# A change to a kernel

A Trainium2 kernel in Tile for eight cores. Each change is traced through the code before it is run; then its result is given, and at the end why.

## The inputs

From the reference program:

~~~python
kernel_name = 'mk_flamingo_gated_d1_seqx_r8_923132'
~~~

The reference program's inputs, by name, type and shape, before any split over the cores:

~~~text
x: bfloat16 [32, 64, 512]
ctx_4096: bfloat16 [32, 64, 512]
mask_1x1xSxS2_ff0: bfloat16 [1, 1, 64, 64]
g_xattn: bfloat16 [1]
g_ffn: bfloat16 [1]
L0_xattn_Wq: bfloat16 [4096, 512]
L0_xattn_Wk: bfloat16 [1024, 512]
L0_xattn_Wv: bfloat16 [1024, 512]
L0_xattn_Wo: bfloat16 [512, 4096]
L0_xattn_q_norm_w: bfloat16 [128]
L0_xattn_k_norm_w: bfloat16 [128]
L0_ffn_gate_w: bfloat16 [16, 512]
L0_ffn_w_gate_up: bfloat16 [16, 256, 512]
L0_ffn_w_down: bfloat16 [16, 512, 128]
L0_ffn_shared_w_gate_up: bfloat16 [1024, 512]
L0_ffn_shared_w_down: bfloat16 [512, 512]
~~~

## The kernel

This version passes the check below.

~~~python
from concourse import mybir
from concourse.masks import make_identity
import concourse.bass as bass
from concourse.libnrt import ArmIdentity
from concourse.kernels.custom_comms.operand import get_peer_info
BF = mybir.dt.bfloat16
F32 = mybir.dt.float32
FH = mybir.dt.float16
ALU = mybir.AluOpType
ACT = mybir.ActivationFunctionType
AX = mybir.AxisListType
PSUM = bass.MemoryType.PSUM
def input_shard_spec():
    C = ("core_a", "core_b", "hbm")
    return {
        "x": (C, None, None),
        "ctx_4096": (C, None, None),
        "L0_xattn_Wq": (C, None),
        "L0_xattn_Wv": (C, None),
        "L0_xattn_Wo": (None, C),
        "L0_ffn_w_gate_up": (C, None, None),
        "L0_ffn_w_down": (C, None, None),
        "L0_ffn_shared_w_gate_up": (C, None),
        "L0_ffn_shared_w_down": (C, None),
    }
def kernel(tc, ins, outs):
    nc = tc.nc
    out = outs[0]
    x, ctx = ins["x"], ins["ctx_4096"]
    Wq, Wk, Wv, Wo = (ins["L0_xattn_" + n] for n in ("Wq", "Wk", "Wv", "Wo"))
    GU, DN = ins["L0_ffn_w_gate_up"], ins["L0_ffn_w_down"]
    SGU, SD, GW = ins["L0_ffn_shared_w_gate_up"], ins["L0_ffn_shared_w_down"], ins["L0_ffn_gate_w"]
    mask = ins["mask_1x1xSxS2_ff0"]
    groups = [list(range(8))]
    NG = 8
    with (
        tc.sbuf_pool(name="per", bufs=1) as per,
        tc.sbuf_pool(name="wk", bufs=2) as wk,
        tc.tile_pool(name="psA", bufs=2, space=PSUM) as psA,
        tc.tile_pool(name="psB", bufs=1, space=PSUM) as psB,
    ):
        early_cm = tc.sbuf_pool(name="early", bufs=1)
        early = early_cm.__enter__()
        ctx_n = early.tile([128, 2, 512], BF, name="ctx_n")
        x_n = per.tile([128, 2, 512], BF, name="x_n")
        wq_n = early.tile([128, 4, 512], BF, name="wq_n")
        wk_n = early.tile([128, 8, 512], BF, name="wk_n")
        wv_n = early.tile([128, 512], BF, name="wv_n")
        wo_n = early.tile([128, 4, 512], BF, name="wo_n")
        gu_n = early.tile([128, 4, 512], BF, name="gu_n")
        dn_n = early.tile([128, 2, 4, 128], BF, name="dn_n")
        sgu_n = early.tile([128, 512], BF, name="sgu_n")
        sd_n = early.tile([64, 512], BF, name="sd_n")
        gw_n = early.tile([16, 512], BF, name="gw_n")
        maskt = per.tile([128, 64], BF, name="maskt")
        nw = per.tile([128, 2], BF, name="nw")
        gts = per.tile([128, 2], BF, name="gts")
        ctx_r = ctx[:, :, :].rearrange("(t b) s d -> (b s) t d", b=2)
        x_r = x[:, :, :].rearrange("(t b) s d -> (b s) t d", b=2)
        wk_r = Wk[:, :].rearrange("(a p) f -> p a f", p=128)
        nc.sync.dma_start(out=wq_n[:], in_=Wq[:, :].rearrange("(a p) f -> p a f", p=128))
        nc.scalar.dma_start(out=x_n[:], in_=x_r)
        nc.sync.dma_start(out=ctx_n[:], in_=ctx_r)
        nc.sync.dma_start(out=wk_n[:, 0:4, :], in_=wk_r[:, 0:4, :])
        with nc.allow_non_contiguous_dma(reason="tiny"):
            nc.sync.dma_start(out=nw[:, 0:1], in_=ins["L0_xattn_q_norm_w"][:].unsqueeze(1))
            nc.sync.dma_start(out=nw[:, 1:2], in_=ins["L0_xattn_k_norm_w"][:].unsqueeze(1))
        ET = mybir.EngineType
        order_cm = tc.manual_schedule(engines={ET.PE, ET.Activation, ET.DVE, ET.Pool})
        order_cm.__enter__()
        ident = per.tile([128, 128], BF, name="ident")
        make_identity(nc, ident[:])
        ones1 = per.tile([128, 1], BF, name="ones1")
        nc.vector.memset(ones1[:], 1.0)
        mhalf = per.tile([128, 8], F32, name="mhalf")
        nc.vector.memset(mhalf[:], -0.5)
        identh = per.tile([128, 128], FH, name="identh")
        nc.vector.tensor_copy(out=identh[:], in_=ident[:])
        iota = per.tile([128, 16], F32, name="iota")
        nc.gpsimd.iota(iota[:], [[1, 16]], base=0, channel_multiplier=0, allow_small_or_imprecise_dtypes=True)
        ptz = [per.tile([128, 2, 4, 128], FH, name=f"ptz{i}") for i in range(2)]
        rot = [0]
        inatt = []
        def big(shape, dt, name):
            if inatt:
                rot[0] = (rot[0] + 1) % 4 if inatt[0] else 2 + (rot[0] + 1) % 2
                if rot[0] < 2:
                    return psB.tile(shape, dt, name=name, tag=f"acc{rot[0]}")
                return psB.tile(shape, dt, name=name, tag="op", bufs=2)
            rot[0] = (rot[0] + 1) % 6
            if rot[0] < 2:
                return psA.tile(shape, dt, name=name, tag="big")
            if rot[0] < 4:
                return psB.tile(shape, dt, name=name, tag="op", bufs=2)
            return psB.tile(shape, dt, name=name, tag=("sp", "pt")[rot[0] - 4])
        def evac(out_ap, in_ap, eng):
            if eng == "v":
                return nc.vector.tensor_copy(out=out_ap, in_=in_ap)
            return nc.scalar.copy(out=out_ap, in_=in_ap)
        def tr4(dst, src, eng, dt=BF, rows=128):
            ps = big([128, 4, rows], dt, "ps_tr")
            for kb in range(4):
                nc.tensor.transpose(ps[:, kb, :], src[:, kb * 128:(kb + 1) * 128], (ident if dt == BF else identh)[0:rows, 0:rows])
            return evac(dst, ps[:], eng)
        def tr8(T, col, srcs, eng, dt=BF):
            ps = big([128, 2, 4, 128], dt, "ps_tr")
            for a in range(2):
                for kb in range(4):
                    nc.tensor.transpose(ps[:, a, kb, :], srcs[a][:, kb * 128:(kb + 1) * 128], (ident if dt == BF else identh)[:])
            return evac(T[:, :, col:col + 256].rearrange("p k (a f) -> p a k f", f=128), ps[:], eng)
        wq_t = [early.tile([128, 4, 256], BF, name=f"wq_t{h}") for h in range(2)]
        wo_t = [early.tile([128, 2, 512], BF, name=f"wo_t{h}") for h in range(2)]
        wv_t = early.tile([128, 4, 128], BF, name="wv_t")
        gu_t = per.tile([128, 4, 512], BF, name="gu_t")
        m_t = per.tile([128, 1792], BF, name="m_t")
        wq_all = [per.tile([128, 8, 4, 256], BF, name=f"wq_all{h}") for h in range(2)]
        wo_all = [per.tile([128, 8, 2, 512], BF, name=f"wo_all{h}") for h in range(2)]
        wkT = early.tile([128, 4, 1024], BF, name="wkT")
        wvT = early.tile([128, 8, 4, 128], BF, name="wvT")
        ctxT = early.tile([128, 4, 256], BF, name="ctxT")
        xT = per.tile([128, 4, 256], FH, name="xT")
        gT = per.tile([128, 4, 16], BF, name="gT")
        def gather(cc, dst, src, sem):
            return cc.remote_dma_broadcast_einops(dst, src, remote_sem=sem, repeat="R p f -> S p R f")
        def prep_wq(h):
            for a in range(2):
                g = tr4(wq_t[h][:, :, a * 128:(a + 1) * 128], wq_n[:, 2 * h + a, :], "vs"[a])
            return g
        def prep_wo(h):
            for j in range(2):
                ps = big([128, 4, 128], BF, "ps_wo")
                for a in range(4):
                    nc.tensor.transpose(ps[:, a, :], wo_n[:, a, (2 * h + j) * 128:(2 * h + j + 1) * 128], ident[:])
                g = evac(wo_t[h][:, j, :], ps[:].rearrange("p a f -> p (a f)"), "vs"[j])
            return g
        def after(load, dep):
            tc.add_manual_dep(load.ins, dep.ins.name, mybir.DependencyInfo(mybir.DependencyClass.Sync, mybir.DependencyReason.DATA), reason="dma queue order")
        cc_cm = tc.collective(replica_groups=groups, shared_outs=[wq_all[0][:], wq_all[1][:], wo_all[0][:], wo_all[1][:], wvT[:]], sems=5)
        cc = cc_cm.__enter__()
        def send(i, dst, src):
            inc = gather(cc, dst, src, cc.sems[i])
            cc.wait_inc(cc.sems[i], inc, acquire=[dst])
        def send_wq(h):
            send((0, 2)[h], wq_all[h][:].rearrange("p r k f -> p r (k f)"), wq_t[h][:].rearrange("p k f -> p (k f)"))
        def send_wo(h):
            send(3 + h, wo_all[h][:].rearrange("p r h f -> p r (h f)"), wo_t[h][:].rearrange("p h f -> p (h f)"))
        prep_wq(0)
        send_wq(0)
        for i in range(2):
            nc.gpsimd.memset(ptz[i][:], 0.0)
        def ln_stats(src):
            st = wk.tile([128, 6], F32, name="st")
            mv = wk.tile([128, 2], F32, name="mv")
            rs = wk.tile([128, 1], F32, name="rs")
            nc.vector.bn_stats(out=st[:], in_=src)
            nc.vector.bn_aggr(out=mv[:], in_=st[:])
            nc.vector.tensor_scalar(out=rs[:], in0=mv[:, 1:2], scalar1=1e-5, scalar2=None, op0=ALU.add)
            nc.gpsimd.tensor_tensor(out=rs[:], in0=rs[:], in1=mhalf[:, 0:1], op=ALU.pow)
            return mv, rs
        def ln_apply(src, dst, mvrs):
            mv, rs = mvrs
            return nc.vector.tensor_scalar(out=dst, in0=src, scalar1=mv[:, 0:1], scalar2=rs[:], op0=ALU.subtract, op1=ALU.mult)
        def ln_lo(src, hi_part, mvrs, lo):
            mv, rs = mvrs
            f = wk.tile([128, 512], F32, name="lnf")
            nb = wk.tile([128, 1], F32, name="nb")
            nc.vector.tensor_scalar(out=nb[:], in0=mv[:, 0:1], scalar1=rs[:], scalar2=-1.0, op0=ALU.mult, op1=ALU.mult)
            nc.scalar.activation(out=f[:], in_=src, func=ACT.Identity, scale=rs[:], bias=nb[:])
            nc.gpsimd.tensor_tensor(out=lo, in0=f[:], in1=hi_part, op=ALU.subtract)
        xh = per.tile([128, 2, 512], FH, name="xh")
        wqk = per.tile([128, 1], F32, name="wqk")
        kT = per.tile([128, 8, 256], FH, name="kT")
        v_sb = per.tile([128, 2, 1024], FH, name="v_sb")
        kh = early.tile([128, 2, 1024], FH, name="kh")
        ksq = early.tile([128, 512], F32, name="ksq")
        kss = early.tile([128, 2, 8], F32, name="kss")
        kps = {}
        def k_mm(half, t):
            hs = slice(half * 512, half * 512 + 512)
            kp = psB.tile([128, 512], F32, name="kp", tag=f"acc{t}")
            for kb in range(4):
                nc.tensor.matmul(kp[:], ctxT[:, kb, t * 128:(t + 1) * 128], wkT[:, kb, hs], start=kb == 0, stop=kb == 3)
            kps[half, t] = kp
        def k_sq2(half):
            for t in range(2):
                for g in range(4):
                    nc.scalar.activation(out=ksq[:, g * 128:(g + 1) * 128], in_=kps[half, t][:, g * 128:(g + 1) * 128], func=ACT.Square, accum_out=kss[:, t, half * 4 + g:half * 4 + g + 1])
            ks = kss[:, :, half * 4:half * 4 + 4]
            nc.vector.tensor_scalar(out=ks, in0=ks, scalar1=1.0 / 128, scalar2=1e-5, op0=ALU.mult, op1=ALU.add)
            nc.gpsimd.tensor_tensor(out=ks, in0=ks, in1=mhalf[:].rearrange("p (t g) -> p t g", t=2), op=ALU.pow)
        def k_sq(half, t):
            kp = kps[half, t]
            for g in range(4):
                nc.scalar.activation(out=ksq[:, g * 128:(g + 1) * 128], in_=kp[:, g * 128:(g + 1) * 128], func=ACT.Square, accum_out=kss[:, t, half * 4 + g:half * 4 + g + 1])
            gs = slice(half * 4, half * 4 + 4)
            nc.vector.tensor_scalar(out=kss[:, t, gs], in0=kss[:, t, gs], scalar1=1.0 / 128, scalar2=1e-5, op0=ALU.mult, op1=ALU.add)
            nc.gpsimd.tensor_tensor(out=kss[:, t, gs], in0=kss[:, t, gs], in1=mhalf[:, 0:4], op=ALU.pow)
        def k_norm(half, t):
            hs = slice(half * 512, half * 512 + 512)
            gs = slice(half * 4, half * 4 + 4)
            return nc.vector.tensor_tensor(
                out=kh[:, t, hs].rearrange("p (g f) -> p g f", f=128),
                in0=kps[half, t][:].rearrange("p (g f) -> p g f", f=128),
                in1=kss[:, t, gs].unsqueeze(2).broadcast_to([128, 4, 128]), op=ALU.mult)
        def k_tr(half, t, name="ps_k"):
            gs = slice(half * 4, half * 4 + 4)
            ps = big([128, 4, 128], FH, name)
            for g in range(4):
                nc.tensor.transpose(ps[:, g, :], kh[:, t, (half * 4 + g) * 128:(half * 4 + g + 1) * 128], identh[:])
            nc.vector.tensor_scalar(out=kT[:, gs, t * 128:(t + 1) * 128], in0=ps[:], scalar1=wqk[:], scalar2=None, op0=ALU.mult)
        mvrs = [ln_stats(x_n[:, t, :]) for t in range(2)]
        tr8(ctxT, 0, [ctx_n[:, 0, :], ctx_n[:, 1, :]], "s")
        prep_wq(1)
        gate = tr8(wkT, 0, [wk_n[:, 0, :], wk_n[:, 1, :]], "s")
        for t in range(2):
            ln_apply(x_n[:, t, :], xh[:, t, :], mvrs[t])
        tr8(wkT, 256, [wk_n[:, 2, :], wk_n[:, 3, :]], "v")
        mask2 = mask[:, :, :, :].rearrange("a b q k -> (a b q) k")
        with nc.allow_non_contiguous_dma(reason="tiny"):
            for d in (
                nc.sync.dma_start(out=wk_n[:, 4:8, :], in_=wk_r[:, 4:8, :]),
                nc.sync.dma_start(out=wv_n[:], in_=Wv[:, :]),
                nc.sync.dma_start(out=wo_n[:], in_=Wo[:, :].rearrange("(a p) f -> p a f", p=128)),
                nc.sync.dma_start(out=maskt[0:64, :], in_=mask2),
                nc.sync.dma_start(out=maskt[64:128, :], in_=mask2),
                nc.sync.dma_start(out=gts[:, 0:1], in_=ins["g_xattn"][:].unsqueeze(0).broadcast_to([128, 1])),
                nc.sync.dma_start(out=gts[:, 1:2], in_=ins["g_ffn"][:].unsqueeze(0).broadcast_to([128, 1])),
            ):
                after(d, gate)
        tr8(xT, 0, [xh[:, 0, :], xh[:, 1, :]], "v", dt=FH)
        k_mm(0, 0)
        k_mm(0, 1)
        k_sq2(0)
        k_norm(0, 0)
        k_norm(0, 1)
        nc.vector.tensor_tensor(out=wqk[:], in0=nw[:, 0:1], in1=nw[:, 1:2], op=ALU.mult)
        def warm(n):
            junk = psB.tile([128, 512], F32, name="junk", tag="sp")
            for _ in range(n):
                nc.tensor.matmul(junk[:], ctxT[:, 0, 0:128], ctxT[:, 0:2, :].rearrange("p k f -> p (k f)"), start=True, stop=True)
        warm(2)
        def late_loads(dep):
            for d in (
                nc.sync.dma_start(out=gu_n[:], in_=GU[:, :, :].rearrange("e (a p) f -> p (e a) f", p=128)),
                nc.sync.dma_start(out=dn_n[:], in_=DN[:, :, :].rearrange("e (a p) f -> p e a f", p=128)),
                nc.sync.dma_start(out=sgu_n[:], in_=SGU[:, :]),
                nc.sync.dma_start(out=sd_n[:], in_=SD[:, :]),
                nc.sync.dma_start(out=gw_n[:], in_=GW[:, :]),
            ):
                after(d, dep)
        def ffn_gu(a, eng):
            tr8(gu_t, a * 256, [gu_n[:, 2 * a, :], gu_n[:, 2 * a + 1, :]], eng)
        def ffn_dn(eng):
            ps = big([128, 8, 128], BF, "ps_dn")
            for e in range(2):
                for a in range(4):
                    nc.tensor.transpose(ps[:, e * 4 + a, :], dn_n[:, e, a, :], ident[:])
            evac(m_t[:, 768:1792].rearrange("p (a f) -> p a f", a=8), ps[:], eng)
        def v_proj(half, t, eng):
            hs = slice(half * 512, half * 512 + 512)
            vp = big([128, 512], F32, "vp")
            for kb in range(4):
                nc.tensor.matmul(vp[:].rearrange("p (r f) -> p r f", r=4), ctxT[:, kb, t * 128:(t + 1) * 128], wvT[:, half * 4:half * 4 + 4, kb, :], start=kb == 0, stop=kb == 3)
            evac(v_sb[:, t, hs], vp[:], eng)
        oT = per.tile([128, 32, 256], FH, name="oT")
        acc = {}
        st_ = [dict() for _ in range(NG)]
        def hi(i):
            return i // 4, 2 * (i % 4)
        def q_mm(i, hp):
            half, s0 = hi(i)
            qp = psA.tile([128, 2, 256], F32, name="qp", tag="big")
            for j in range(2):
                for kb in range(4):
                    nc.tensor.matmul(qp[:, j, :], wq_all[half][:, s0 + hp, kb, j * 128:(j + 1) * 128], xT[:, kb, :], start=kb == 0, stop=kb == 3)
            st_[i]["qp", hp] = qp
        def q_ev(i, hp):
            d = st_[i]
            if hp == 0:
                d["q"] = wk.tile([128, 4, 4, 64], FH, name="q_sb")
                d["q2"] = wk.tile([128, 4, 4, 64], BF, name="q2")
            qv = d["qp", hp][:].rearrange("p j (b s) -> p j b s", s=64)
            qo = d["q"][:, :, hp * 2:hp * 2 + 2, :].rearrange("p b j s -> p j b s")
            return (nc.vector.tensor_copy if hp else nc.scalar.copy)(out=qo, in_=qv)
        def q_sq(i, hp):
            d = st_[i]
            nc.scalar.activation(out=d["q2"][:, :, hp * 2:hp * 2 + 2, :], in_=d["q"][:, :, hp * 2:hp * 2 + 2, :], func=ACT.Square)
        def s_mm(i):
            d = st_[i]
            _, s0 = hi(i)
            d["ssq"] = ssq = psB.tile([128, 8], F32, name="ssq", tag="pt")
            d["sp"] = sp = psB.tile([128, 8, 64], F32, name="sp", tag="sp")
            for hp in range(2):
                for b in range(4):
                    n = hp * 4 + b
                    nc.tensor.matmul(ssq[:, n:n + 1], d["q2"][:, b, hp * 2:hp * 2 + 2, :].rearrange("p j s -> p (j s)"), ones1[:], start=True, stop=True)
            for hp in range(2):
                for b in range(4):
                    n = hp * 4 + b
                    nc.tensor.matmul(sp[:, n, :], d["q"][:, b, hp * 2:hp * 2 + 2, :].rearrange("p j s -> p (j s)"), kT[:, s0 + hp, b * 64:(b + 1) * 64], start=True, stop=True)
        def bsl(t):
            return slice(0, 4) if t is None else slice(2 * t, 2 * t + 2)
        def hb(ap):
            return ap.rearrange("p (h b) -> p h b", b=4)
        def hbk(ap):
            return ap.rearrange("p (h b) k -> p h b k", b=4)
        def c_tiles(i):
            d = st_[i]
            if "rq" not in d:
                d["rq"] = wk.tile([128, 8], F32, name="rq")
                d["t1"] = wk.tile([128, 8, 64], F32, name="t1")
                d["nm"] = wk.tile([128, 8], F32, name="nm")
                d["ex"] = wk.tile([128, 8, 64], FH, name="ex")
                d["sm"] = wk.tile([128, 8], F32, name="sm")
                d["pr"] = wk.tile([128, 8, 64], FH, name="pr")
            return d
        def c_rq(i, t=None):
            d = c_tiles(i)
            rq, bs = hb(d["rq"][:])[:, :, bsl(t)], bsl(t)
            nc.vector.tensor_scalar(out=rq, in0=hb(d["ssq"][:])[:, :, bs], scalar1=128e-5, scalar2=None, op0=ALU.add)
            nc.gpsimd.tensor_tensor(out=rq, in0=rq, in1=hb(mhalf[:])[:, :, bs], op=ALU.pow)
        def bc(ap, t):
            return hb(ap)[:, :, bsl(t)].unsqueeze(3).broadcast_to([128, 2, 4 if t is None else 2, 64])
        def c_t1(i, t=None):
            d = c_tiles(i)
            t1 = hbk(d["t1"][:])[:, :, bsl(t)]
            nc.vector.tensor_tensor(out=t1, in0=hbk(d["sp"][:])[:, :, bsl(t)], in1=bc(d["rq"][:], t), op=ALU.mult)
            nc.gpsimd.tensor_tensor(out=t1, in0=t1, in1=maskt[:].unsqueeze(1).unsqueeze(1).broadcast_to([128, 2, 4 if t is None else 2, 64]), op=ALU.add)
        def c_max(i, t=None):
            d = c_tiles(i)
            nc.vector.tensor_reduce(out=hb(d["nm"][:])[:, :, bsl(t)], in_=hbk(d["t1"][:])[:, :, bsl(t)], axis=AX.X, op=ALU.max)
        def c_sub(i, t=None):
            d = c_tiles(i)
            t1 = hbk(d["t1"][:])[:, :, bsl(t)]
            nc.gpsimd.tensor_tensor(out=t1, in0=t1, in1=bc(d["nm"][:], t), op=ALU.subtract)
        def c_exp(i, t=None):
            d = c_tiles(i)
            nc.scalar.activation(out=hbk(d["ex"][:])[:, :, bsl(t)], in_=hbk(d["t1"][:])[:, :, bsl(t)], func=ACT.Exp)
        def c_sum(i, t=None):
            d = c_tiles(i)
            sm = hb(d["sm"][:])[:, :, bsl(t)]
            nc.vector.tensor_reduce(out=sm, in_=hbk(d["ex"][:])[:, :, bsl(t)], axis=AX.X, op=ALU.add)
        def c_rcp(i):
            sm = st_[i]["sm"]
            nc.vector.reciprocal(out=sm[:], in_=sm[:])
        def c_prm(i, t=None):
            d = c_tiles(i)
            nc.vector.tensor_tensor(out=hbk(d["pr"][:])[:, :, bsl(t)], in0=hbk(d["ex"][:])[:, :, bsl(t)], in1=bc(d["sm"][:], t), op=ALU.mult)
        def pt_mm(i, t=None):
            d = st_[i]
            tl = range(2) if t is None else [t]
            pt = psB.tile([128, 2, 2, 128], FH, name="pt", tag="pt")
            for tt in tl:
                for hp in range(2):
                    nc.tensor.transpose(pt[:, tt, hp, :], hbk(d["pr"][:])[:, hp, 2 * tt:2 * tt + 2, :].rearrange("p b k -> p (b k)"), identh[:])
            z = ptz[i % 2]
            ts = slice(0, 2) if t is None else slice(t, t + 1)
            for half in range(2):
                pp = slice(half * 64, half * 64 + 64)
                nc.scalar.copy(out=z[pp, ts, :, pp], in_=pt[pp, ts].rearrange("p t hp (j s) -> p t (hp j) s", s=64))
        def pv_mm(i, tl=(0, 1)):
            _, s0 = hi(i)
            z = ptz[i % 2]
            for t in tl:
                op_ = psB.tile([128, 4, 128], F32, name="op_", tag="op", bufs=2)
                for hp in range(2):
                    nc.tensor.matmul(op_[:, 2 * hp:2 * hp + 2, :], v_sb[:, t, (s0 + hp) * 128:(s0 + hp + 1) * 128], z[:, t, 2 * hp:2 * hp + 2, :], start=True, stop=True)
                st_[i]["op", t] = op_
        def o_ev(i, tl=(0, 1), eng="s"):
            for t in tl:
                evac(oT[:, i * 4:i * 4 + 4, t * 128:(t + 1) * 128], st_[i]["op", t][:], eng)
        def o_mm(t, i, j0=0, j1=4):
            half, s0 = hi(i)
            if t not in acc:
                acc[t] = psB.tile([128, 512], F32, name=f"at{t}", tag=f"acc{t}")
            for j in range(j0, j1):
                hd = i * 4 + j
                nc.tensor.matmul(acc[t][:], oT[:, hd, t * 128:(t + 1) * 128], wo_all[half][:, s0 + j // 2, j % 2, :], start=hd == 0, stop=hd == 31)
        late_ = {}
        def open_ffn():
            cc_cm.__exit__(None, None, None)
            early_cm.__exit__(None, None, None)
            late_["cm"] = tc.tile_pool(name="late", bufs=1, reuse_waits="tile")
            late_["p"] = late_["cm"].__enter__()
            late_["gu"] = gu_all = late_["p"].tile([128, 8, 4, 512], BF, name="gu_all")
            late_["m"] = m_all = late_["p"].tile([128, 8, 1792], BF, name="m_all")
            with tc.collective(replica_groups=groups, shared_outs=[gu_all[:], m_all[:]], sems=2, stream="ffn") as c2:
                inc2 = gather(c2, gu_all[:].rearrange("p r k f -> p r (k f)"), gu_t[:].rearrange("p k f -> p (k f)"), c2.sems[0])
                inc3 = gather(c2, m_all[:], m_t[:], c2.sems[1])
                c2.wait_inc(c2.sems[0], inc2, acquire=[gu_all[:]])
                c2.wait_inc(c2.sems[1], inc3, acquire=[m_all[:]])
        inatt.append(0)
        rot[0] = 0
        tg = per.tile([128, 2], F32, name="tg")
        q_mm(0, 0)
        q_ev(0, 0)
        q_mm(0, 1)
        q_ev(0, 1)
        q_sq(0, 0)
        q_sq(0, 1)
        send_wq(1)
        q_mm(1, 0)
        q_ev(1, 0)
        k_tr(0, 0)
        k_tr(0, 1)
        tr8(wkT, 512, [wk_n[:, 4, :], wk_n[:, 5, :]], "v")
        s_mm(0)
        c_rq(0)
        tr8(wkT, 768, [wk_n[:, 6, :], wk_n[:, 7, :]], "s")
        tr4(wv_t[:], wv_n[:], "v")
        send(1, wvT[:].rearrange("p r k f -> p r (k f)"), wv_t[:].rearrange("p k f -> p (k f)"))
        q_mm(1, 1)
        late_loads(q_ev(1, 1))
        q_sq(1, 0)
        q_sq(1, 1)
        c_t1(0)
        k_mm(1, 0)
        k_mm(1, 1)
        k_sq2(1)
        s_mm(1)
        c_rq(1)
        c_max(0)
        c_sub(0)
        prep_wo(0)
        q_mm(2, 0)
        q_ev(2, 0)
        k_norm(1, 0)
        k_norm(1, 1)
        q_mm(2, 1)
        q_ev(2, 1)
        prep_wo(1)
        inatt[0] = 1
        k_tr(1, 0)
        k_tr(1, 1)
        q_sq(2, 0)
        q_sq(2, 1)
        c_t1(1)
        c_exp(0)
        send_wo(0)
        v_proj(0, 0, "v")
        s_mm(2)
        c_rq(2)
        ffn_gu(0, "s")
        v_proj(0, 1, "s")
        send_wo(1)
        for i in range(3, NG):
            j1, j2, j3 = i - 1, i - 2, i - 3
            c_max(j2)
            c_sub(j2)
            c_sum(j3)
            c_rcp(j3)
            c_prm(j3)
            q_mm(i, 0)
            q_ev(i, 0)
            c_t1(j1)
            q_sq(i, 0)
            q_mm(i, 1)
            q_ev(i, 1)
            pt_mm(j3)
            q_sq(i, 1)
            c_exp(j2)
            if i >= 4:
                o_mm(0, i - 4)
            else:
                ffn_gu(1, "v")
                v_proj(1, 0, "s")
                tr4(m_t[:, 0:512].rearrange("p (k f) -> p k f", k=4), sgu_n[:], "v")
                ffn_dn("v")
                v_proj(1, 1, "s")
                tr4(m_t[:, 512:768].rearrange("p (k f) -> p k f", k=4), sd_n[:], "v", rows=64)
                tr4(gT[:], gw_n[:], "s", rows=16)
            pv_mm(j3)
            o_ev(j3)
            s_mm(i)
            c_rq(i)
            if i == 3:
                nc.scalar.activation(out=tg[:], in_=gts[:], func=ACT.Tanh)
                open_ffn()
        c_sum(5)
        c_rcp(5)
        c_prm(5)
        c_max(6)
        c_sub(6)
        c_t1(7)
        o_mm(1, 0)
        o_mm(1, 1)
        pt_mm(5)
        c_exp(6)
        c_sum(6)
        c_max(7)
        c_sub(7)
        c_rcp(6)
        c_prm(6)
        o_mm(0, 4)
        pv_mm(5)
        o_ev(5)
        o_mm(1, 2)
        o_mm(1, 3)
        c_exp(7)
        pt_mm(6)
        c_sum(7)
        c_rcp(7)
        c_prm(7)
        o_mm(0, 5)
        o_mm(1, 4)
        pv_mm(6)
        pt_mm(7)
        o_ev(6, eng="v")
        o_mm(1, 5)
        pv_mm(7)
        o_ev(7, (0,))
        o_ev(7, (1,), eng="v")
        o_mm(0, 6)
        o_mm(0, 7)
        o_mm(1, 6)
        o_mm(1, 7)
        late, late_cm, gu_all, m_all = late_["p"], late_["cm"], late_["gu"], late_["m"]
        at = acc
        inatt.clear()
        x1 = late.tile([128, 2, 512], F32, name="x1")
        x2h = xh
        x2T = xT
        x2l = late.tile([128, 2, 512], FH, name="x2l")
        x2lT = late.tile([128, 4, 256], FH, name="x2lT")
        cT = late.tile([16, 256], FH, name="cT")
        silu_warm = wk.tile([128, 1], F32, name="silu_warm")
        nc.scalar.activation(out=silu_warm[:], in_=mhalf[:, 0:1], func=ACT.Silu)
        def ln2_a(t):
            nc.vector.scalar_tensor_tensor(out=x1[:, t, :], in0=at[t][:], scalar=tg[:, 0:1], in1=x_n[:, t, :], op0=ALU.mult, op1=ALU.add)
            return ln_stats(x1[:, t, :])
        def x2_tr(t, src, dst):
            for h in range(2):
                ps = big([128, 2, 128], FH, "ps_x2")
                for k in range(2):
                    kb = 2 * h + k
                    nc.tensor.transpose(ps[:, k, :], src[:, t, kb * 128:(kb + 1) * 128], identh[:])
                evac(dst[:, 2 * h:2 * h + 2, t * 128:(t + 1) * 128], ps[:], "vs"[h])
        def router_a(t):
            lp = psB.tile([128, 16], F32, name="lp", tag=f"acc{t}")
            for part in range(2):
                for kb in range(4):
                    nc.tensor.matmul(lp[:], (x2T, x2lT)[part][:, kb, t * 128:(t + 1) * 128], gT[:, kb, :], start=part + kb == 0, stop=part + kb == 4)
            lg = wk.tile([128, 16], F32, name="lg")
            nc.vector.tensor_copy(out=lg[:], in_=lp[:])
            mx = wk.tile([128, 8], F32, name="mx")
            ix = wk.tile([128, 8], mybir.dt.uint32, name="ix")
            ixf = wk.tile([128, 2], F32, name="ixf")
            nc.vector.max(out=mx[:], in_=lg[:])
            dd = wk.tile([128, 1], F32, name="dd")
            nc.vector.tensor_tensor(out=dd[:], in0=mx[:, 0:1], in1=mx[:, 1:2], op=ALU.subtract)
            nc.scalar.activation(out=dd[:], in_=dd[:], func=ACT.Tanh, scale=0.5)
            nc.vector.max_index(out=ix[:], in_max=mx[:], in_values=lg[:])
            nc.vector.tensor_copy(out=ixf[:], in_=ix[:, 0:2])
            w12 = wk.tile([128, 2], F32, name="w12")
            nc.gpsimd.tensor_scalar(out=w12[:, 0:1], in0=dd[:], scalar1=0.5, scalar2=0.5, op0=ALU.mult, op1=ALU.add)
            nc.gpsimd.tensor_scalar(out=w12[:, 1:2], in0=dd[:], scalar1=-0.5, scalar2=0.5, op0=ALU.mult, op1=ALU.add)
            c1 = wk.tile([128, 16], F32, name="c1")
            c2 = wk.tile([128, 16], F32, name="c2")
            cb = wk.tile([128, 16], FH, name="cb")
            nc.gpsimd.tensor_scalar(out=c1[:], in0=iota[:], scalar1=ixf[:, 0:1], scalar2=w12[:, 0:1], op0=ALU.is_equal, op1=ALU.mult)
            nc.gpsimd.tensor_scalar(out=c2[:], in0=iota[:], scalar1=ixf[:, 1:2], scalar2=w12[:, 1:2], op0=ALU.is_equal, op1=ALU.mult)
            nc.gpsimd.tensor_tensor(out=cb[:], in0=c1[:], in1=c2[:], op=ALU.add)
            return cb
        c_dram = [nc.dram_tensor(f"c_dram{t}", [16, 128], FH) for t in range(2)]
        c_all = wo_all[0][:].rearrange("p r h f -> p (r h f)")[:, 0:4096].bitcast(FH).rearrange("p (u e t) -> p u e t", u=2, e=16)
        def router_b(t, cb):
            ts = slice(t * 128, (t + 1) * 128)
            cp = big([16, 128], FH, "cp")
            nc.tensor.transpose(cp[:], cb[:], identh[:])
            nc.vector.tensor_copy(out=cT[:, ts], in_=cp[:])
            nc.sync.dma_start(out=c_dram[t][:, :], in_=cT[:, ts])
            nc.sync.dma_start(out=c_all[:, t], in_=c_dram[t][:, :].unsqueeze(0).broadcast_to([128, 16, 128]))
        wq_flat = [w[:].rearrange("p r k f -> p (r k f)") for w in wq_all]
        acts = wq_flat[1][:, 0:5120].rearrange("p (i t) -> p i t", t=256)
        tms, cbps = {}, {}
        def up(i, t=None):
            ts = slice(0, 256) if t is None else slice(t * 128, t * 128 + 128)
            n = ts.stop - ts.start
            gp = big([128, 2, n], F32, "gp")
            for j in range(2):
                for kb in range(4):
                    if i < 4:
                        w = m_all[:, j * 4 + i, kb * 128:(kb + 1) * 128]
                    else:
                        r, el = (i - 4) // 2, (i - 4) % 2
                        o = el * 256 + j * 128
                        w = gu_all[:, r, kb, o:o + 128]
                    nc.tensor.matmul(gp[:, j, :], w, x2T[:, kb, ts], start=kb == 0, stop=kb == 3)
            sg = wk.tile([128, 256], BF, name="sg", bufs=3)
            nc.scalar.activation(out=sg[:, ts], in_=gp[:, 0, :], func=ACT.Silu)
            nc.vector.tensor_tensor(out=acts[:, i, ts], in0=gp[:, 1, :], in1=sg[:, ts], op=ALU.mult)
        def combine(t, i0, i1):
            ts = slice(t * 128, (t + 1) * 128)
            nc.vector.tensor_tensor(out=acts[:, i0:i1, ts], in0=acts[:, i0:i1, ts], in1=c_all[:, t, i0 - 4:i1 - 4, :], op=ALU.mult)
        mr0 = ln2_a(0)
        ln_apply(x1[:, 0, :], x2h[:, 0, :], mr0)
        x2_tr(0, x2h, x2T)
        mr1 = ln2_a(1)
        ln_apply(x1[:, 1, :], x2h[:, 1, :], mr1)
        up(0, 0)
        up(1, 0)
        ln_lo(x1[:, 0, :], x2h[:, 0, :], mr0, x2l[:, 0, :])
        for i in range(2, 6):
            up(i, 0)
        x2_tr(1, x2h, x2T)
        up(6, 0)
        up(7, 0)
        x2_tr(0, x2l, x2lT)
        ln_lo(x1[:, 1, :], x2h[:, 1, :], mr1, x2l[:, 1, :])
        up(0, 1)
        up(1, 1)
        cb0 = router_a(0)
        up(2, 1)
        up(3, 1)
        x2_tr(1, x2l, x2lT)
        up(4, 1)
        up(5, 1)
        cb1 = router_a(1)
        router_b(0, cb0)
        up(6, 1)
        up(7, 1)
        up(8)
        up(9)
        router_b(1, cb1)
        for i in range(10, 20):
            up(i)
            if i == 17:
                combine(0, 4, 16)
        combine(0, 16, 20)
        y_bf = wq_flat[1][:, 5120:6144].rearrange("p (t f) -> p t f", t=2)
        y_all = [wq_flat[0][:, 0:4096].rearrange("p (r f) -> p r f", r=8)] + [wq_flat[0][:, 4096 + h * 2048:6144 + h * 2048].rearrange("p (r f) -> p r f", r=8) for h in range(2)]
        out_r = out[:, :, :].rearrange("(r t b) s d -> t (b s) r d", t=2, b=2)
        def down(ps, t, c0, cn):
            for i in range(20):
                if i < 4:
                    r0, rn = c0 // 64, cn // 64
                    w = m_all[:, r0:r0 + rn, 512 + i * 64:512 + (i + 1) * 64]
                    o = ps.rearrange("p (r f) -> p r f", r=rn)
                else:
                    r, el = (i - 4) // 2, (i - 4) % 2
                    w = m_all[:, r, 768 + el * 512 + c0:768 + el * 512 + c0 + cn]
                    o = ps
                nc.tensor.matmul(o, acts[:, i, t * 128:(t + 1) * 128], w, start=i == 0, stop=i == 19)
        at_logical = {a.logical: a.pa for a in (ArmIdentity(k, n=128) for k in range(128))}
        def ship(cc, n, t, c0, cn):
            src = y_bf[:, t, c0:c0 + cn]
            for arm in tc.SwitchCoreId([ET.Pool], n=128):
                rank = arm.logical % 8
                base = arm.logical - rank
                root = at_logical[base]
                if rank:
                    peer = get_peer_info(arm.pa, root)
                    cc.remote_dma(y_all[n][:, rank, :], src, remote_sem=cc.sems[n], pid=root.pnc, routing_id=root.rid, dma_engine_mask=peer.peer_dma_mask)
                else:
                    if n == 0:
                        cc.wait_entry_barrier(synchronizes=[y_all[n]])
                    total = sum(get_peer_info(at_logical[base + r], root).peer_dma_mask.bit_count() for r in range(1, 8))
                    cc.wait_inc(cc.sems[n], total, acquire=[y_all[n]])
            nc.scalar.dma_start(out=out_r[t][:, 0, c0:c0 + cn], in_=src)
            nc.sync.dma_start(out=out_r[t][:, 1:8, c0:c0 + cn], in_=y_all[n][:, 1:8, :])
        def finish_y(ps, t, c0, cn):
            nc.vector.scalar_tensor_tensor(out=y_bf[:, t, c0:c0 + cn], in0=ps, scalar=tg[:, 1:2], in1=x1[:, t, c0:c0 + cn], op0=ALU.mult, op1=ALU.add)
        with tc.collective(replica_groups=groups, shared_outs=y_all, sems=3, stream="out") as cc:
            yp = psB.tile([128, 512], F32, name="yp0", tag="acc0")
            down(yp[:], 0, 0, 512)
            combine(1, 4, 20)
            finish_y(yp[:], 0, 0, 512)
            ship(cc, 0, 0, 0, 512)
            for h in range(2):
                yh = psB.tile([128, 256], F32, name="yh", tag=("acc1", "acc0")[h])
                down(yh[:], 1, h * 256, 256)
                finish_y(yh[:], 1, h * 256, 256)
                ship(cc, 1 + h, 1, h * 256, 256)
        order_cm.__exit__(None, None, None)
        late_cm.__exit__(None, None, None)
~~~

## The check

Each version is built for the chip and then run in the instruction-level simulator with its race detector on. The run must end, and the outputs must be finite and agree with the reference within bounds. A version can fail by a data race, a semaphore race, a deadlock, NaN or inf, wrong values, a read of memory that it has not written, or a refusal by the build. The simulator fills memory that was never written with NaN and refuses most reads of bytes that still belong to an earlier tile. Tile gives a tile its slot at its first write; tiles of one tag take their slots in the order in which the code first writes them, while other ready work may be reordered; a deadlock over slots is found when the kernel is built. The race detector takes semaphore waits and drains, with what follows from them, as order. Queue order serves between TensorE's matmuls and transposes, except in the row-tile case below; on another engine it does not order a compute instruction's write after an earlier compute instruction's read, whatever the distance. It also counts as data races, when nothing orders them, two engines on one PSUM bank and 32-partition quadrant, reads included; two matmuls from different row tiles of one tiling mode into one bank and quadrant; and two Pool instructions in which different Q7 cores both read or both write the same 16 partitions, the cores being counted from each operand's start partition. A wait on an engine's compute instruction covers its earlier compute instructions. Most reads of SBUF or PSUM bytes last written under another tensor's name are refused, padding included.

## Change 1, to the kernel above

~~~diff
--- before.py
+++ after.py
@@ -102,8 +102,8 @@
             for kb in range(4):
                 nc.tensor.transpose(ps[:, kb, :], src[:, kb * 128:(kb + 1) * 128], (ident if dt == BF else identh)[0:rows, 0:rows])
             return evac(dst, ps[:], eng)
-        def tr8(T, col, srcs, eng, dt=BF):
-            ps = big([128, 2, 4, 128], dt, "ps_tr")
+        def tr8(T, col, srcs, eng, dt=BF, tag=None):
+            ps = psB.tile([128, 2, 4, 128], dt, name="ps_tr", tag=tag) if tag else big([128, 2, 4, 128], dt, "ps_tr")
             for a in range(2):
                 for kb in range(4):
                     nc.tensor.transpose(ps[:, a, kb, :], srcs[a][:, kb * 128:(kb + 1) * 128], (ident if dt == BF else identh)[:])
@@ -231,8 +231,6 @@
         k_mm(0, 0)
         k_mm(0, 1)
         k_sq2(0)
-        k_norm(0, 0)
-        k_norm(0, 1)
         nc.vector.tensor_tensor(out=wqk[:], in0=nw[:, 0:1], in1=nw[:, 1:2], op=ALU.mult)
         def warm(n):
             junk = psB.tile([128, 512], F32, name="junk", tag="sp")
@@ -396,18 +394,20 @@
         q_ev(0, 0)
         q_mm(0, 1)
         q_ev(0, 1)
+        k_norm(0, 0)
+        k_norm(0, 1)
         q_sq(0, 0)
         q_sq(0, 1)
         send_wq(1)
         q_mm(1, 0)
         q_ev(1, 0)
+        tr8(wkT, 512, [wk_n[:, 4, :], wk_n[:, 5, :]], "s", tag="sp")
         k_tr(0, 0)
         k_tr(0, 1)
-        tr8(wkT, 512, [wk_n[:, 4, :], wk_n[:, 5, :]], "v")
+        tr8(wkT, 768, [wk_n[:, 6, :], wk_n[:, 7, :]], "v", tag="pt")
+        tr4(wv_t[:], wv_n[:], "v")
         s_mm(0)
         c_rq(0)
-        tr8(wkT, 768, [wk_n[:, 6, :], wk_n[:, 7, :]], "s")
-        tr4(wv_t[:], wv_n[:], "v")
         send(1, wvT[:].rearrange("p r k f -> p r (k f)"), wv_t[:].rearrange("p k f -> p (k f)"))
         q_mm(1, 1)
         late_loads(q_ev(1, 1))
@@ -430,6 +430,7 @@
         q_ev(2, 1)
         prep_wo(1)
         inatt[0] = 1
+        v_proj(0, 0, "s")
         k_tr(1, 0)
         k_tr(1, 1)
         q_sq(2, 0)
@@ -437,11 +438,10 @@
         c_t1(1)
         c_exp(0)
         send_wo(0)
-        v_proj(0, 0, "v")
+        v_proj(0, 1, "v")
         s_mm(2)
         c_rq(2)
         ffn_gu(0, "s")
-        v_proj(0, 1, "s")
         send_wo(1)
         for i in range(3, NG):
             j1, j2, j3 = i - 1, i - 2, i - 3
@@ -467,13 +467,14 @@
                 tr4(m_t[:, 0:512].rearrange("p (k f) -> p k f", k=4), sgu_n[:], "v")
                 ffn_dn("v")
                 v_proj(1, 1, "s")
+            pv_mm(j3)
+            if i == 3:
                 tr4(m_t[:, 512:768].rearrange("p (k f) -> p k f", k=4), sd_n[:], "v", rows=64)
                 tr4(gT[:], gw_n[:], "s", rows=16)
-            pv_mm(j3)
             o_ev(j3)
             s_mm(i)
             c_rq(i)
-            if i == 3:
+            if i == 4:
                 nc.scalar.activation(out=tg[:], in_=gts[:], func=ACT.Tanh)
                 open_ffn()
         c_sum(5)
@@ -528,13 +529,13 @@
         def ln2_a(t):
             nc.vector.scalar_tensor_tensor(out=x1[:, t, :], in0=at[t][:], scalar=tg[:, 0:1], in1=x_n[:, t, :], op0=ALU.mult, op1=ALU.add)
             return ln_stats(x1[:, t, :])
-        def x2_tr(t, src, dst):
+        def x2_tr(t, src, dst, engs="vs"):
             for h in range(2):
                 ps = big([128, 2, 128], FH, "ps_x2")
                 for k in range(2):
                     kb = 2 * h + k
                     nc.tensor.transpose(ps[:, k, :], src[:, t, kb * 128:(kb + 1) * 128], identh[:])
-                evac(dst[:, 2 * h:2 * h + 2, t * 128:(t + 1) * 128], ps[:], "vs"[h])
+                evac(dst[:, 2 * h:2 * h + 2, t * 128:(t + 1) * 128], ps[:], engs[h])
         def router_a(t):
             lp = psB.tile([128, 16], F32, name="lp", tag=f"acc{t}")
             for part in range(2):
@@ -596,33 +597,37 @@
         ln_apply(x1[:, 0, :], x2h[:, 0, :], mr0)
         x2_tr(0, x2h, x2T)
         mr1 = ln2_a(1)
-        ln_apply(x1[:, 1, :], x2h[:, 1, :], mr1)
         up(0, 0)
         up(1, 0)
+        up(2, 0)
+        ln_apply(x1[:, 1, :], x2h[:, 1, :], mr1)
+        for i in range(3, 6):
+            up(i, 0)
+        x2_tr(1, x2h, x2T, "ss")
+        up(6, 0)
         ln_lo(x1[:, 0, :], x2h[:, 0, :], mr0, x2l[:, 0, :])
-        for i in range(2, 6):
-            up(i, 0)
-        x2_tr(1, x2h, x2T)
-        up(6, 0)
         up(7, 0)
+        up(0, 1)
+        up(1, 1)
+        up(2, 1)
+        up(3, 1)
         x2_tr(0, x2l, x2lT)
         ln_lo(x1[:, 1, :], x2h[:, 1, :], mr1, x2l[:, 1, :])
-        up(0, 1)
-        up(1, 1)
+        up(4, 1)
         cb0 = router_a(0)
-        up(2, 1)
-        up(3, 1)
-        x2_tr(1, x2l, x2lT)
-        up(4, 1)
         up(5, 1)
-        cb1 = router_a(1)
-        router_b(0, cb0)
         up(6, 1)
         up(7, 1)
         up(8)
+        x2_tr(1, x2l, x2lT)
+        router_b(0, cb0)
         up(9)
+        cb1 = router_a(1)
+        up(10)
+        up(11)
+        up(12)
         router_b(1, cb1)
-        for i in range(10, 20):
+        for i in range(13, 20):
             up(i)
             if i == 17:
                 combine(0, 4, 16)
~~~

### Trace

1. The diff, hunk by hunk.
- `tr8` gains `tag=None`. With a tag, `ps_tr` comes straight from `psB` and `big` is not called, so `rot` does not advance.
- `k_norm(0, 0/1)` moves from before `warm` to after `q_ev(0, 1)`. It touches `kps` (acc0, acc1), `kss` and `kh`.
- `tr8(wkT, 512)` moves before `k_tr(0, *)`, evacuates on ScalarE and uses tag `sp`. `tr8(wkT, 768)` and `tr4(wv_t)` move before `s_mm(0)`. The 768 one evacuates on VectorE and uses tag `pt`.
- `v_proj(0, 0)` moves before `k_tr(1, 0)` with engine `s`. `v_proj(0, 1)` moves before `s_mm(2)` with engine `v`.
- In the loop at i=3, the `sd_n` and `gw_n` `tr4` calls move from before `pv_mm(j3)` to between `pv_mm(j3)` and `o_ev(j3)`. Tanh and `open_ffn` move from i=3 to i=4.
- `x2_tr` gains `engs`. The second phase reorders `up`, `ln_apply`, `ln_lo`, `x2_tr`, `router_a` and `router_b`.

2. Tagged `tr8`. The shape [128, 2, 4, 128] in bf16 is 1024 x 2 = 2048 bytes, one bank. PSUM holds big x 2, acc0, acc1, op x 2, sp and pt, which is 8 banks, so no bank is added. Does tag `sp` still hold something? Its last tile is `junk` from `warm(2)`, which only TensorE touches. Tag `pt` last held a `big` tile from the setup, already evacuated in code order. `s_mm(0)` then takes `pt` for `ssq` and `sp` for scores after both evacuations in code order. Closed by the `return evac(...)` inside `tr8`.

3. `k_norm(0, t)` later. Could acc0 or acc1 be retaken before the read? After `inatt.append(0)`, `big` computes `2 + (rot[0] + 1) % 2`, so it returns only `op`. `q_mm` takes `big` in `psA`. The next acc writers are `k_mm(1, 0)` and `k_mm(1, 1)`, further down. `kh` is written by `k_norm(0, *)` before `k_tr(0, *)` reads it. `k_sq2(0)` has already filled `kss` columns 0 to 3. No fault here.

4. `v_proj(0, 0)` moved. It reads `ctxT` and `wvT`; `wvT` is acquired by `send(1, ...)`, which stands earlier. Which bank does it take? The rotation must be counted, since `inatt[0]` is now 1 and acc0 and acc1 become possible.
- `rot[0] = 0` is set after the append. `k_tr(0,0)` gives 3, `k_tr(0,1)` 2, and the two tagged `tr8` calls change nothing. `tr4(wv_t)` gives 3, `prep_wo(0)` 2 and 3, `prep_wo(1)` 2 and 3.
- With `inatt[0] = 1` the rule is `(rot + 1) % 4`: `v_proj(0,0)` 0 (acc0), `k_tr(1,0)` 1 (acc1), `k_tr(1,1)` 2 (op), `v_proj(0,1)` 3 (op), `ffn_gu(0)` 0.
- Is acc0 free at `v_proj(0,0)`? `k_norm(1, 0)` and `k_norm(1, 1)` read `kps[1, *]` before `prep_wo(1)`, so both acc tiles have had their last reader by then in code order.

5. Rotation inside i=3: `ffn_gu(1)` 1 (acc1), `v_proj(1,0)` 2 (op), `tr4` of `sgu_n` 3 (op), `ffn_dn` 0 (acc0), `v_proj(1,1)` 1 (acc1), `tr4` of `sd_n` 2 (op), `tr4` of `gw_n` 3 (op). The unchanged code reaches the same two values: it has nine calls before the switch instead of seven, and both counts end at 3. The tags are therefore the same; what differs is their place relative to `pv_mm(0)`.

6. Order of tag `op` at i=3, two slots. `v_proj(1,0)` and the `sgu_n` tile are evacuated earlier in code. `pv_mm(0)` then writes `op_` for t=0 and `op_` for t=1, filling both slots. Their only readers are in `o_ev(0)`: `evac(oT[...], st_[i]["op", t][:], eng)` with `eng="s"`. The next `op` tile is now the `sd_n` transpose tile, and after it the `gw_n` tile. Each needs an `op_` tile released, hence an `o_ev(0)` copy on ScalarE.

7. Can those ScalarE copies run first? `order_cm = tc.manual_schedule(engines={ET.PE, ET.Activation, ET.DVE, ET.Pool})` covers this region, so these four engines keep the written order. On ScalarE, `tr4(gT[:], gw_n[:], "s", rows=16)` issues its copy before `o_ev(0)`.
- The `gT` copy waits for the `gw_n` transposes on TensorE.
- Those come after the `sd_n` transposes, and both groups wait for `op` slots.
- The slots are released only by the `o_ev(0)` copies.
- The `o_ev(0)` copies stand behind the `gT` copy on ScalarE, whose queue the Trainium skill's PSUM page describes as strict FIFO.
This is a closed cycle. The `sd_n` copy on VectorE does not break it, as it frees only its own tile, which cannot be written yet.

8. Could another free bank serve? `big` returns `psB.tile(..., tag="op", bufs=2)` for rot 2 and 3, so acc0, sp and pt are not candidates. Could the two extra tiles share one slot? Even if `sd_n` had a slot, `gw_n` would take the other `op_` slot, and the same ScalarE order blocks it. Formerly both `tr4` calls preceded `pv_mm(j3)`, and `o_ev(j3)` followed it directly, so no reader stood behind a blocked copy.

9. `open_ffn` at i=4. `early` is left after every `early` reader: `gw_n` and `sd_n` are read at i=3. `tg` is written at i=4 and first read in `ln2_a`. At i=4 `o_mm(0, 0)` reads `wo_all`, which lives in `per`. Nothing further arises there.

10. Second phase. `x2_tr(1, x2h, x2T, "ss")` follows `ln_apply` for t=1 and precedes `up(0, 1)`. `x2_tr(0, x2l, ...)` follows `ln_lo` for t=0 and precedes `router_a(0)`. `x2_tr(1, x2l, ...)` precedes `router_a(1)`. `router_b(0)` precedes `combine(0, 4, 16)` at i=17, and `router_b(1)` precedes `combine(1, 4, 20)`. The new engine letters are VectorE or ScalarE reads of PSUM, which the Trainium skill's PSUM page allows.

11. Weighing. The moves of steps 2 to 4, 9 and 10 close on their lines. The cycle of step 7 depends on no timing: two `op` slots, both held by `op_`, and the ScalarE copy that frees them ordered behind a copy that needs them. The build, which finds slot deadlocks, should stop at i=3 before any simulation.

Verdict before the run: it deadlocks (chance of passing: 4 in 100).

### Result

The version deadlocked.

~~~text
concourse.bass_interp.DeadlockException: Deadlock detected!
Tile ps_tr_662 (needed by I-663, InstMatmult from kernel.py::103) is waiting for a slot of tag 'op' of pool 'psB' (bufs=2); all of that tag's slots are held by op__656, op__659.
If the tiles on a line above must be live at the same time, raise bufs= for their tag or give some of them another tag.
Core 0, ins I-664, InstMatmult from kernel.py::103 deadlocked waiting for instruction I-663, InstMatmult from kernel.py::103 to start in instruction I-664
Core 0, ins I-665, InstMatmult from kernel.py::103 deadlocked waiting for instruction I-664, InstMatmult from kernel.py::103 to start in instruction I-665
Core 0, ins I-667, InstTensorCopy from kernel.py::98 deadlocked waiting for instruction I-663, InstMatmult from kernel.py::103 to complete in instruction I-667
Core 0, ins I-667, InstTensorCopy from kernel.py::98 deadlocked waiting for instruction I-665, InstMatmult from kernel.py::103 to complete in instruction I-667
Core 0, ins I-667, InstTensorCopy from kernel.py::98 deadlocked waiting for instruction I-666, InstMatmult from concourse/k
~~~

## Trying a fix

Step 7 found this cycle. In the message `ps_tr_662` is the `sd_n` tile, I-663 its first transpose, I-667 its VectorE copy; `op__656` and `op__659` are the tiles of `pv_mm(0)`. The repair must place `o_ev(j3)` ahead of both late `tr4` calls.

~~~diff
--- before.py
+++ after.py
@@ -469,8 +469,8 @@
                 v_proj(1, 1, "s")
             pv_mm(j3)
+            o_ev(j3)
             if i == 3:
                 tr4(m_t[:, 512:768].rearrange("p (k f) -> p k f", k=4), sd_n[:], "v", rows=64)
                 tr4(gT[:], gw_n[:], "s", rows=16)
-            o_ev(j3)
             s_mm(i)
             c_rq(i)
~~~

Both `o_ev(0)` copies now need only `pv_mm(0)` and precede the `gT` copy on ScalarE, so they free the two `op` slots for the `sd_n` and `gw_n` tiles, whose own copies precede `pv_mm(1)`. No tile or tag is added. What remains is a fault that the build stop hid, in the later `open_ffn` or the reordered second phase; their reads and writes close on recounting. Chance of passing: 88 in 100.

The patched version passed the check.

The run confirms that the patch cures the fault and that no second one trips this check, though the patched version was not run on a chip. It keeps the transposes after `pv_mm(j3)` and gives up only the written place of the `gT` copy ahead of `o_ev(0)`. "The repair must place `o_ev(j3)` ahead of both" is too strong: by the same reading, which was not run, ahead of the `gw_n` `tr4` is enough. No other hunk was tested alone.

## Why change 1 failed

The deciding rule, from the code and the message, is that a reader which releases a slot must not be ordered behind an instruction that needs that slot. `tc.manual_schedule` fixes the order on both PE and Activation, so neither queue can step round it. Before the change these lines were protected by having both `tr4` calls ahead of `pv_mm(j3)`, with `o_ev(j3)` directly after it.

On a chip. The build stops while the instructions are being ordered, so no program exists and nothing reaches a chip.

The trace in hindsight. The verdict of the trace was right, and steps 6 and 7 decided it. The rotation of step 5 recounts correctly: seven calls before the switch against nine, both ending at 3.

Step 8 is false in "`gw_n` would take the other `op_` slot, and the same ScalarE order blocks it". Had `sd_n` received a slot, its VectorE copy would have freed that slot for `gw_n`, and the chain could proceed.

The patched version keeps the moves outside this hunk, so its pass agrees with the closings of steps 2 to 4, 9 and 10.

To carry over. When a tile request is moved between the writes that fill all slots of its tag and the reads that release them, work out the tag and check, under a fixed per-engine order, that the read which must free a slot for the new tile is not queued behind work that needs that tile.
